# A change to a kernel

A Trainium2 kernel in raw Bass. Each change is traced through the code before it is run; then its result is given, and at the end why.

## The inputs

From the reference program:

~~~python
kernel_name = 'mk_cond_resid_d4_seqx_r2_3bbf1d'
~~~

The reference program's inputs, by name, type and shape:

~~~text
x: float32 [128, 128, 2048]
cond_128: float32 [128, 128]
fside_S_0: float32 [128]
L0_cond_weight: float32 [128, 32, 9]
L0_cond_c_weight: float32 [128, 128]
L1_cond_W0: float32 [128, 128]
L1_cond_b0: float32 [128]
L1_cond_W1: float32 [128, 128]
L1_cond_b1: float32 [128]
L1_cond_W2: float32 [128, 8]
L1_cond_b2: float32 [8]
L1_cond_weight: float32 [8, 128, 128, 1]
L1_cond_bias_k: float32 [8, 128]
L2_cond_weight: float32 [128, 32, 9]
L2_cond_c_weight: float32 [128, 128]
L3_cond_W0: float32 [128, 128]
L3_cond_b0: float32 [128]
L3_cond_W1: float32 [128, 128]
L3_cond_b1: float32 [128]
L3_cond_W2: float32 [128, 8]
L3_cond_b2: float32 [8]
L3_cond_weight: float32 [8, 128, 128, 1]
L3_cond_bias_k: float32 [8, 128]
~~~

## The kernel

This version passes the check below. Lines that stand in the diff are not repeated here, as marked.

~~~python
from contextlib import ExitStack
import concourse.bass as bass
from concourse import mybir
F32 = mybir.dt.float32
ALU = mybir.AluOpType
ACT = mybir.ActivationFunctionType
AX = mybir.AxisListType
P = 128
GROUPS = 4
CG = P // GROUPS
PH = 4
PAR = 2
BLOCK = PH * PAR
BANK = 512
PB = 2
PRODUCTS = 4
ONLY_EVEN, BOTH, SIGNED, ONLY_ODD = range(PRODUCTS)
PROD_ORDER = (BOTH, SIGNED, ONLY_EVEN, ONLY_ODD)
A, B_HALF = 0, 1
def conditioned_layers(nc, x, wide, bias_k, b2, select, experts, expert_rows, conv_w, out):
    B, C, L = x.shape
    PAIRS = B // PB
    EXPERTS = bias_k.shape[0]
    R = L // BLOCK
    ROW = R + 1
    XROW = L + BLOCK
    T = PB * ROW
    HALF = PH * T + 1
    SLICE = P * P // PH
    SETS = SLICE // BANK
    LEAD = 2
    assert C == P and B == P and PB * R == BANK and PAR * R == BANK and PAIRS > 4
    mix_dram = [nc.dram_tensor(f"mix_dram{m}", (B, P * P), F32).ap() for m in range(2)]
    with ExitStack() as ctx:
        def sb(name, shape, dtype=F32):
            return ctx.enter_context(nc.sbuf_tensor(name, shape, dtype))
        def sem(name):
            return ctx.enter_context(nc.semaphore(name))
        xin = sb("xin", [P, PB * XROW])
        x2 = sb("x2", [P, PAR * HALF])
        diff0 = sb("diff0", [P, 4, PH * T])
        diff2 = sb("diff2", [P, 2, PH * T])
        shared = [sb(f"shared{v}", [P, 2, GROUPS, BANK]) for v in range(2)]
        y = [sb(f"y{v}", [P, PAR, GROUPS, PB, R]) for v in range(2)]
        outb = sb("outb", [P, PB, L])
        mixw = [sb(f"mixw{m}", [P, PB, GROUPS, P]) for m in range(2)]
        prod_w = [sb(f"prod_w{v}", [P, PRODUCTS, PH, P]) for v in range(2)]
        bias_table = sb("bias_table", [P, B + 2 * LEAD * PB, 2])
        bias_now = sb("bias_now", [P, (LEAD + 1) * PB, 2])
        wide_sb = sb("wide_sb", [P, wide.shape[1]])
        bias_k_sb = sb("bias_k_sb", [EXPERTS, 2, P])
        select_sb = sb("select_sb", [EXPERTS, EXPERTS, P])
        b2_sb = sb("b2_sb", [1, 2, EXPERTS])
        ones = sb("ones", [1, P])
        hid = [{"h": sb(f"h{m}", [P, P]), "h1": sb(f"h1_{m}", [P, P]), "nmax": sb(f"nmax{m}", [P, 1]),
                "exp": sb(f"exp{m}", [P, EXPERTS]), "sum": sb(f"den{m}", [P, 1]), "inv": sb(f"inv{m}", [P, 1]),
                "att": sb(f"att{m}", [P, EXPERTS]), "att_t": sb(f"att_t{m}", [P, B]),
                "beta": sb(f"beta{m}", [P, B])} for m in range(2)]
# ... lines 59 to 64 stand in the diff
        taps = [x2[:, 0:3 * BANK], shared[1][:].rearrange("p n g c -> p (n g c)")[:, 0:3 * BANK]]
        taps = [t.rearrange("p (d s c) -> p d s c", d=3, s=PH) for t in taps]
        wide_at = [0]
        def field(cols):
            wide_at[0] += cols
            return wide_sb[:, wide_at[0] - cols:wide_at[0]]
        emb_sb, eye_sb, small_eye, fside_sb = field(B), field(P), field(CG), field(1)
        ctx_sb = [field(P) for _ in range(2)]
        par = [{"w0": field(P), "w1": field(P), "w2": field(EXPERTS), "b0": field(1), "b1": field(1)}
# ... lines 74 to 79 stand in the diff
        x2_clear = sem("x2_clear")
        edges_clear = sem("edges_clear")
        rows_loaded = [sem(f"rows_loaded{m}") for m in range(2)]
        experts_loaded = sem("experts_loaded")
        dve_step = sem("dve_step")
        filled = sem("filled")
        mlp_pe = sem("mlp_pe")
        mlp_act = sem("mlp_act")
        max_ready = sem("max_ready")
        att_ready = sem("att_ready")
        att_t_ready = sem("att_t_ready")
        ctx_pe = sem("ctx_pe")
        beta_ready = sem("beta_ready")
        spread_pe = sem("spread_pe")
        scaled_ready = sem("scaled_ready")
# ... lines 95 to 102 stand in the diff
        diff_ready = [sem(f"diff_ready{v}") for v in range(2)]
        conv_done = [sem(f"conv_done{v}") for v in range(2)]
        shared_ready = [sem(f"shared_ready{v}") for v in range(2)]
        sums_taken = [sem(f"sums_taken{v}") for v in range(2)]
        y_ready = [sem(f"y_ready{v}") for v in range(2)]
        mix_loaded = [sem(f"mix_loaded{m}") for m in range(2)]
        mix_done = [sem(f"mix_done{m}") for m in range(2)]
# ... lines 110 to 116 stand in the diff
        def pipeline(eng, step):
            step(0)
            step(1)
            with nc.Fori(2, PAIRS - 2, engines=[eng.engine], hint_back_edge=True) as i:
                step(i)
            for i in range(PAIRS - 2, PAIRS + 2):
                step(i)
        def has_front(i):
            return not (whole(i) and i >= PAIRS)
        def has_middle(i):
            return not (whole(i) and not 1 <= i <= PAIRS)
        def has_back(i):
            return not (whole(i) and i < 2)
        def has_next(i):
            return not (whole(i) and i + 1 >= PAIRS)
        def diff_of(v, kind):
            if v == 0:
                return diff0[:, PROD_ORDER.index(kind)]
            return {BOTH: diff2[:, 0], SIGNED: diff2[:, 1], ONLY_EVEN: diff0[:, 0], ONLY_ODD: diff0[:, 1]}[kind]
        block = ctx.enter_context(nc.Block())
        @block.sync
        def _(sp):
# ... lines 139 to 153 stand in the diff
                src = mix_dram[m].rearrange("b (g i o) -> i b g o", g=GROUPS, i=CG)
# ... lines 155 to 169 stand in the diff
                        sp.wait_ge(out_ready, PB * (i - 2) + b + 1)
                        sp.dma_start(out[PB * (i - 2) + b], outb[:, b, :]).then_inc(out_stored[b], 16)
                    if has_middle(i):
                        sp.wait_ge(mix_done[1], PB * (i - 1))
                        load_mix(1, i - 1)
# ... lines 175 to 181 stand in the diff
            for b in range(PB):
                sp.wait_ge(out_stored[b], 16 * PAIRS)
        @block.gpsimd
        def _(pool):
            for b in range(PB):
# ... lines 187 to 193 stand in the diff
                step[0] += 1
                ins.then_inc(taps_step, 1)
                pool.wait_ge(taps_step, step[0])
            for v in range(2):
                before, middle, after = (taps[v][:, d] for d in range(3))
                w = prod_w[v]
                for s in range(PH):
                    centre = middle[:, s, CG * s:CG * (s + 1)]
                    e = pool.tensor_tensor(centre, centre, small_eye, ALU.add)
                done(e)
                pool.tensor_scalar(middle, middle, 0.5, None, ALU.mult)
                done(pool.tensor_tensor(w[:, ONLY_ODD], before, after, ALU.add))
                done(pool.tensor_scalar(w[:, ONLY_EVEN], w[:, ONLY_ODD], 0.5, None, ALU.mult))
                pool.tensor_tensor(w[:, BOTH], w[:, ONLY_EVEN], middle, ALU.add)
                done(pool.tensor_tensor(w[:, SIGNED], middle, w[:, ONLY_EVEN], ALU.subtract))
                pool.tensor_copy(w[:, ONLY_EVEN], before)
                pool.tensor_scalar(w[:, ONLY_ODD], after, -1.0, None, ALU.mult).then_inc(taps_ready, 1)
            pool.wait_ge(taps_ready, 2)
# ... lines 212 to 218 stand in the diff
            for v in range(2):
                pe.matmul(psum[:, v, 3, 0:B], ctx_sb[v], emb_sb, start=True, stop=True).then_inc(ctx_pe, 1)
# ... lines 221 to 226 stand in the diff
                pe.matmul(psum[:, m, 2, 0:EXPERTS], ones[0:1, 0:B], b2_sb[:, m, :], start=False,
                          stop=True).then_inc(mlp_pe, 1)
            pe.wait_ge(beta_ready, 2)
            for m in range(2):
                pe.wait_ge(att_ready, 1 + m)
                for r in range(PH):
# ... lines 233 to 269 stand in the diff
                    for g in range(GROUPS):
                        at = slice(CG * g, CG * (g + 1))
                        mm = pe.matmul(psum[:, half, g, :], prod_w[v][at, kind, s, :], diff[at, s, :, 0:R],
                                       start=first and s == 0, stop=last and s == PH - 1, skip_group_check=True)
                mm.then_inc(conv_done[v], 1)
            def outer_products(v, n):
                even = diff_of(v, ONLY_EVEN).rearrange("p (s b m) -> p s b m", s=PH, b=PB)
                odd = diff_of(v, ONLY_ODD).rearrange("p (s b m) -> p s b m", s=PH, b=PB)
                lower, upper = slice(0, P // 2), slice(P // 2, P)
                def one_set(kind, diff, half, s, cols, g, stop):
                    at = slice(CG * g, CG * (g + 1))
                    return pe.matmul(psum[cols, half, g, :], prod_w[v][at, kind, s, cols], diff[at, s, :, 0:R],
                                     start=False, stop=stop, skip_group_check=True)
                pe.wait_ge(shared_ready[v], 2 * n + 1)
                for s in (3, 2):
                    for g in range(GROUPS):
                        one_set(ONLY_EVEN, even, A, s, slice(0, P), g, False)
                for s in (0, 1):
                    for g in range(GROUPS):
                        mm = one_set(ONLY_EVEN, even, A, s, lower, g, s == 1)
                    if s == 0:
                        pe.wait_ge(shared_ready[v], 2 * n + 2)
                    else:
                        mm.then_inc(conv_done[v], 1)
                    for g in range(GROUPS):
                        one_set(ONLY_ODD, odd, B_HALF, s + 2, upper, g, False)
                for s in (0, 1):
                    for g in range(GROUPS):
                        mm = one_set(ONLY_ODD, odd, B_HALF, s, slice(0, P), g, s == 1)
                mm.then_inc(conv_done[v], 1)
            def mix(m, half, b):
                for g in range(GROUPS):
                    for r in range(PH):
                        at = slice(CG * r, CG * (r + 1))
                        mm = pe.matmul(psum[:, half, r, :], mixw[m][at, b, g, :], y[m][at, :, g, b, :],
                                       start=g == 0, stop=g == GROUPS - 1)
# ... lines 306 to 321 stand in the diff
                if has_front(i):
                    pe.wait_ge(sums_taken[0], 2 * i + 1)
                elif has_middle(i):
                    pe.wait_ge(x2_ready, PB * PAIRS)
                else:
                    pe.wait_ge(sums_taken[1], 2 * n + 2)
                pe.wait_ge(y_ready[1], 2 * n + 2)
                pe.wait_ge(mix_loaded[1], MIX_LOADS * (n + 1))
                mix(1, A, 0)
                if has_front(i):
                    pe.wait_ge(sums_taken[0], 2 * i + 2)
                mix(1, B_HALF, 1)
            def middle(i):
                n = i - 1
# ... lines 336 to 396 stand in the diff
                    nc.scalar.activation(hid[m][hout][:], psum[:, m, layer, 0:B], ACT.Gelu,
                                         bias=par[m][bias]).then_inc(mlp_act, 1)
            for m in range(2):
# ... lines 400 to 412 stand in the diff
                    if not (whole(n) and n == 0):
                        act.wait_ge(y_ready[v], 2 * n)
                    nc.scalar.copy(shared[v][:, j], psum[:, half, :, :]).then_inc(shared_ready[v], 1)
                for j, half in enumerate((A, B_HALF)):
                    act.wait_ge(conv_done[v], PRODUCTS * n + 3 + j)
                    nc.scalar.copy(y[v][:, j].rearrange("p g b m -> p g (b m)"), psum[:, half, :, :]
                                   ).then_inc(sums_taken[v], 1)
            def step(i):
                if not (whole(i) and i == 0):
                    if has_middle(i):
                        act.wait_ge(x2_ready, PB * i)
                    else:
                        act.wait_ge(out_ready, PB * (i - 2))
                act.wait_ge(bias_ready, 2)
# ... lines 427 to 437 stand in the diff
                        act.wait_ge(mix_done[1], PB * n + b + 1)
                        if not (whole(i) and i == 2):
                            act.wait_ge(out_stored[b], 16 * n)
                        nc.scalar.activation(
                            outb[:, b, :].rearrange("p (m j r) -> p m j r", j=PAR, r=PH),
                            psum[:, b, :, :].rearrange("p r (j m) -> p m j r", j=PAR), ACT.Identity,
                            bias=bias_now[:, b, 1:2]).then_inc(out_ready, 1)
# ... lines 445 to 452 stand in the diff
                    for b in range(PB):
                        act.wait_ge(mix_done[0], PB * i + b + 1)
                        into = x2[:].rearrange("p (j c) -> p j c", j=PAR)[:, :, 0:PH * T]
# ... lines 456 to 461 stand in the diff
            chain = [0]
            def link(ins):
                chain[0] += 1
                ins.then_inc(dve_step, 1)
                dve.wait_ge(dve_step, chain[0])
            def diff_of_xin(n, kinds):
                dve.wait_ge(x_loaded, 16 * PB * (n + 1))
                eighths = xin[:].rearrange("p (m c) -> p c m", c=BLOCK)
                at = [eighths[:, PH * (q % 2):PH * (q % 2 + 1), q // 2:q // 2 + T - 1] for q in range(4)]
                make_diffs(0, at, kinds, lambda kind: diff_of(0, kind).rearrange(
                    "p (s c) -> p s c", s=PH)[:, :, 0:T - 1])
            def diff_of_x2(n, kinds):
                dve.wait_ge(x2_ready, PB * (n + 1))
                size = PH * T - 1
                at = [x2[:, start:start + size] for start in (HALF - 1, 0, HALF, 1)]
                make_diffs(1, at, kinds, lambda kind: diff_of(1, kind)[:, 0:size])
            def make_diffs(v, at, kinds, into):
                for kind in kinds:
                    in0, in1, op = {ONLY_EVEN: (at[0], at[2], ALU.subtract), BOTH: (at[1], at[2], ALU.add),
                                    SIGNED: (at[2], at[1], ALU.subtract), ONLY_ODD: (at[1], at[3], ALU.subtract)}[kind]
                    nc.vector.tensor_tensor(into(kind), in0, in1, op).then_inc(diff_ready[v], 1)
            nc.vector.memset(ones[:], 1.0).then_inc(filled, 1)
            for m in range(2):
# ... lines 485 to 491 stand in the diff
                                        ).then_inc(beta_ready, 1)
            for m in range(2):
                dve.wait_ge(mlp_pe, 5 + m)
                nc.vector.tensor_reduce(hid[m]["nmax"][:], psum[:, m, 2, 0:EXPERTS], AX.X, ALU.max,
                                        negate=True).then_inc(max_ready, 1)
            for m in range(2):
                h = hid[m]
                dve.wait_ge(mlp_act, 5 + m)
                link(nc.vector.reciprocal(h["inv"][:], h["sum"][:]))
                nc.vector.tensor_scalar(h["att"][:], h["exp"][:], h["inv"][:], None, ALU.mult).then_inc(att_ready, 1)
            for m in range(2):
                dve.wait_ge(mlp_pe, 7 + m)
                for r in range(PH):
                    at = slice(CG * r, CG * r + EXPERTS)
# ... lines 506 to 532 stand in the diff
                dve.wait_ge(shared_ready[v], 2 * n + 2)
                dve.wait_ge(sums_taken[v], 2 * n + 1)
                nc.vector.tensor_tensor(flat[:, 0], flat[:, 0], kept[:, 1], ALU.subtract).then_inc(y_ready[v], 1)
                dve.wait_ge(sums_taken[v], 2 * n + 2)
                nc.vector.tensor_tensor(flat[:, 1], flat[:, 1], kept[:, 0], ALU.add).then_inc(y_ready[v], 1)
            def step(i):
                if has_middle(i):
                    diff_of_x2(i - 1, (BOTH, SIGNED))
                    if has_front(i):
                        dve.wait_ge(conv_done[0], PRODUCTS * i + 1)
                    diff_of_x2(i - 1, (ONLY_EVEN,))
                    if has_front(i):
                        dve.wait_ge(conv_done[0], PRODUCTS * i + 2)
                    diff_of_x2(i - 1, (ONLY_ODD,))
# ... lines 547 to 559 stand in the diff
                if has_middle(i):
                    outputs(1, i - 1)
            pipeline(dve, step)
def kernel(x, cond_128, fside_S_0, L0_cond_weight, L0_cond_c_weight, L1_cond_W0, L1_cond_b0, L1_cond_W1, L1_cond_b1,
           L1_cond_W2, L1_cond_b2, L1_cond_weight, L1_cond_bias_k, L2_cond_weight, L2_cond_c_weight, L3_cond_W0,
           L3_cond_b0, L3_cond_W1, L3_cond_b1, L3_cond_W2, L3_cond_b2, L3_cond_weight, L3_cond_bias_k):
    import numpy as np
    import concourse.bacc as bacc
    from concourse.bass_utils import run_bass_kernel_spmd
    nc = bacc.Bacc("TRN2", target_bir_lowering=False, num_devices=1)
    arrays = {}
    def give(name, a):
        a = np.ascontiguousarray(a)
        arrays[name] = a
        return nc.dram_tensor(name, a.shape, mybir.dt.from_np(a.dtype), kind="ExternalInput").ap()
    def blocks(w):
        w = np.asarray(w)
        o, c, k = w.shape
        pad = k // 2
        w = w.reshape(o // c, c, c, k).transpose(0, 2, 3, 1)
        t = np.zeros((o // c, c, 3, 4, 4, c), np.float32)
        for d in range(3):
            for s in range(4):
                for r in range(4):
                    tap = 4 * (d - 1) + s - r + pad
                    if 0 <= tap < k:
                        t[:, :, d, s, r] = w[:, :, tap]
        return t.reshape(o, 3, 4, 4 * c)
    def expert_rows(w, eye):
        w = np.asarray(w)[..., 0].transpose(0, 2, 1)
        return np.concatenate([w, eye[None]], axis=0).reshape(w.shape[0] + 1, -1)
    def expert_matrices(w):
        return np.asarray(w)[..., 0].transpose(2, 0, 1)
    def col(a):
        return np.asarray(a).reshape(-1, 1)
    x = np.asarray(x)
    p = x.shape[1]
    experts = np.asarray(L1_cond_bias_k).shape[0]
    eye = np.eye(p, dtype=np.float32)
    small = np.eye(p // 4, dtype=np.float32)
    wide = [np.asarray(cond_128).T, eye, np.concatenate([small] * 4), col(fside_S_0),
            np.asarray(L0_cond_c_weight).T, np.asarray(L2_cond_c_weight).T,
            L1_cond_W0, L1_cond_W1, L1_cond_W2, col(L1_cond_b0), col(L1_cond_b1),
            L3_cond_W0, L3_cond_W1, L3_cond_W2, col(L3_cond_b0), col(L3_cond_b1)]
    args = {
        "x": give("x", x),
        "wide": give("wide", np.concatenate([np.asarray(a) for a in wide], axis=1)),
        "bias_k": give("bias_k", np.stack([np.asarray(L1_cond_bias_k), np.asarray(L3_cond_bias_k)], axis=1)),
        "b2": give("b2", np.stack([np.asarray(L1_cond_b2), np.asarray(L3_cond_b2)])[None]),
        "select": give("select", np.repeat(np.eye(experts, dtype=np.float32)[:, :, None], p, axis=2)),
        "experts": [give("experts_1", expert_matrices(L1_cond_weight)),
                    give("experts_3", expert_matrices(L3_cond_weight))],
        "expert_rows": [give("expert_rows_1", expert_rows(L1_cond_weight, eye)),
                        give("expert_rows_3", expert_rows(L3_cond_weight, eye))],
        "conv_w": [give("conv_w0", blocks(L0_cond_weight)), give("conv_w2", blocks(L2_cond_weight))],
        "out": nc.dram_tensor("out", x.shape, F32, kind="ExternalOutput").ap(),
    }
    conditioned_layers(nc, **args)
    r = run_bass_kernel_spmd(nc, [arrays], core_ids=[0])
    return r.results[0]["out"]
~~~

## The check

Each version is built for the chip and then run in the instruction-level simulator with its race detector on. The run must end, and the outputs must be finite and agree with the reference within bounds. A version can fail by a data race, a semaphore race, a deadlock, NaN or inf, wrong values, a read of memory that it has not written, or a refusal by the build. The simulator fills memory that was never written with NaN and refuses most reads of bytes that still belong to an earlier tile. The race detector takes semaphore waits and drains, with what follows from them, as order. Queue order serves between TensorE's matmuls and transposes, except in the row-tile case below; on another engine it does not order a compute instruction's write after an earlier compute instruction's read, whatever the distance. It also counts as data races, when nothing orders them, two engines on one PSUM bank and 32-partition quadrant, reads included; two matmuls from different row tiles of one tiling mode into one bank and quadrant; and two Pool instructions in which different Q7 cores both read or both write the same 16 partitions, the cores being counted from each operand's start partition. A wait on an engine's compute instruction covers its earlier compute instructions. Most reads of SBUF or PSUM bytes last written under another tensor's name are refused, padding included.

## Change 1, to the kernel above

~~~diff
--- before.py
+++ after.py
@@ -59,6 +59,7 @@
         psum = ctx.enter_context(nc.psum_tensor("psum", [P, 2, 4, BANK], F32))
         rows = [diff2[:].rearrange("p n c -> p (n c)")[:, 0:SLICE], outb[:].rearrange("p b l -> p (b l)")]
         staging = y[1][:].rearrange("p j g b r -> p j (g b r)").rearrange("p j (r c) -> p j r c", r=PH)
+        late_staging = shared[0][:]
         early = y[0][:].rearrange("p j g b r -> p (j g b r)").rearrange("p (n c) -> p n c", n=4)
         expert_sb = [early[:, m].rearrange("p (k o) -> p k o", k=EXPERTS) for m in range(2)]
         scaled = [early[:, 2 + m].rearrange("p (k b) -> p k b", k=EXPERTS) for m in range(2)]
@@ -74,6 +75,8 @@
                for _ in range(2)]
         assert wide_at[0] == wide.shape[1]
         par_loaded = sem("par_loaded")
+        small_loaded = sem("small_loaded")
+        select_loaded = sem("select_loaded")
         taps_loaded = sem("taps_loaded")
         taps_step = sem("taps_step")
         taps_ready = sem("taps_ready")
@@ -95,8 +98,8 @@
         bias_pe = sem("bias_pe")
         bias_ready = sem("bias_ready")
         agg_pe = sem("agg_pe")
-        agg_act = sem("agg_act")
-        agg_dve = sem("agg_dve")
+        first_taken = sem("first_taken")
+        next_taken = [sem(f"next_taken{v}") for v in range(2)]
         agg_stored = [sem(f"agg_stored{v}") for v in range(2)]
         picked = sem("picked")
         x_loaded = sem("x_loaded")
@@ -110,7 +113,7 @@
         x2_ready = sem("x2_ready")
         out_ready = sem("out_ready")
         out_stored = [sem(f"out_stored{b}") for b in range(PB)]
-        PAR_LOADS = 16 * 4
+        SMALL_LOADS = 16 * 2
         MIX_LOADS = 16 * PH
         def whole(i):
             return isinstance(i, int)
@@ -139,15 +142,18 @@
             def load_x(n):
                 for b in range(PB):
                     sp.dma_start(xin[:, b * XROW + PH:b * XROW + PH + L], x[PB * n + b]).then_inc(x_loaded, 16)
-            def store_agg(m):
+            def store_agg(m, j, source):
+                sp.dma_start(mix_dram[m].rearrange("b (r c) -> b r c", r=PH)[:, :, j * BANK:(j + 1) * BANK],
+                             source).then_inc(agg_stored[j % 2], 16)
+            def store_first():
                 for j in range(SETS):
-                    q = m * SETS + j
-                    if q % 2 == 0:
-                        sp.wait_ge(agg_act, q // 2 + 1)
-                    else:
-                        sp.wait_ge(agg_dve, q // 2 + 1)
-                    sp.dma_start(mix_dram[m].rearrange("b (r c) -> b r c", r=PH)[:, :, j * BANK:(j + 1) * BANK],
-                                 staging[:, q % 2]).then_inc(agg_stored[q % 2], 16)
+                    sp.wait_ge(first_taken, j + 1)
+                    store_agg(0, j, staging[:, j % 2])
+            def store_next(sets, source):
+                for j in sets:
+                    sp.wait_ge(next_taken[j % 2], j // 2 + 1)
+                    store_agg(1, j, source[:, j % 2])
+            def all_stored(m):
                 for v in range(2):
                     sp.wait_ge(agg_stored[v], 16 * (m + 1) * SETS // 2)
             def load_mix(m, n):
@@ -155,15 +161,23 @@
                 for r in range(PH):
                     sp.dma_start(mixw[m][CG * r:CG * (r + 1)], src[:, bass.ds(PB * n, PB)]
                                  ).then_inc(mix_loaded[m], 16)
+            sp.wait_ge(par_loaded, 16)
             load_x(0)
+            store_first()
             sp.wait_ge(diff_ready[0], PRODUCTS)
             load_x(1)
+            all_stored(0)
+            load_mix(0, 0)
             def step(i):
                 if whole(i) and i == 0:
-                    store_agg(0)
-                    load_mix(0, 0)
+                    store_next((0, 1), staging)
+                    sp.wait_ge(mix_done[0], PB)
+                    load_mix(0, 1)
+                    store_next((2, 3), staging)
                 if whole(i) and i == 1:
-                    store_agg(1)
+                    store_next((4, 5), staging)
+                    store_next((6, 7), late_staging)
+                    all_stored(1)
                     load_mix(1, 0)
                 if has_back(i):
                     for b in range(PB):
@@ -175,7 +189,7 @@
                 if not (whole(i) and i + 2 >= PAIRS):
                     sp.wait_ge(diff_ready[0], PRODUCTS * (i + 2))
                     load_x(i + 2)
-                if has_next(i):
+                if has_next(i) and not (whole(i) and i == 0):
                     sp.wait_ge(mix_done[0], PB * (i + 1))
                     load_mix(0, i + 1)
             pipeline(sp, step)
@@ -187,7 +201,7 @@
                 pool.memset(xin[:, b * XROW:b * XROW + PH], 0.0)
                 e = pool.memset(xin[:, b * XROW + PH + L:(b + 1) * XROW], 0.0)
             e.then_inc(edges_clear, 1)
-            pool.wait_ge(par_loaded, PAR_LOADS)
+            pool.wait_ge(par_loaded, 16)
             pool.wait_ge(taps_loaded, 32)
             step = [0]
             def done(ins):
@@ -212,7 +226,7 @@
             pool.memset(x2[:], 0.0).then_inc(x2_clear, 1)
         @block.tensor
         def _(pe):
-            pe.wait_ge(par_loaded, PAR_LOADS)
+            pe.wait_ge(par_loaded, 16)
             pe.wait_ge(filled, 1)
             for m in range(2):
                 pe.matmul(psum[:, m, 0, 0:B], par[m]["w0"], emb_sb, start=True, stop=True).then_inc(mlp_pe, 1)
@@ -221,6 +235,7 @@
             for m in range(2):
                 pe.wait_ge(mlp_act, 1 + m)
                 pe.matmul(psum[:, m, 1, 0:B], par[m]["w1"], hid[m]["h"][:], start=True, stop=True).then_inc(mlp_pe, 1)
+            pe.wait_ge(small_loaded, SMALL_LOADS)
             for m in range(2):
                 pe.wait_ge(mlp_act, 3 + m)
                 pe.matmul(psum[:, m, 2, 0:EXPERTS], hid[m]["h1"][:], par[m]["w2"], start=True, stop=False)
@@ -233,37 +248,41 @@
                     mm = pe.matmul(psum[CG * r:CG * r + EXPERTS, m, 3, 0:B], hid[m]["att"][:], eye_sb,
                                    start=True, stop=True)
                 mm.then_inc(mlp_pe, 1)
-            for m in range(2):
-                pe.wait_ge(att_t_ready, 1 + m)
+            def spread(m):
+                if m == 0:
+                    pe.wait_ge(select_loaded, 16)
+                else:
+                    pe.wait_ge(scaled_ready, 1)
                 for k in range(EXPERTS):
-                    mm = pe.matmul(psum[:, m, k // 4, B * (k % 4):B * (k % 4 + 1)], select_sb[:, k, :],
+                    mm = pe.matmul(psum[:, B_HALF, k // 4, B * (k % 4):B * (k % 4 + 1)], select_sb[:, k, :],
                                    hid[m]["att_t"][0:EXPERTS, :], start=True, stop=True)
                 mm.then_inc(spread_pe, 1)
             def fold_bias(m):
+                if m == 0:
+                    pe.wait_ge(experts_loaded, 32)
                 pe.wait_ge(scaled_ready, m + 1)
-                pe.wait_ge(experts_loaded, 32)
-                into = psum[:, m, 2, 0:B]
+                into = psum[:, B_HALF, 2, B * m:B * (m + 1)]
                 for k in range(EXPERTS):
                     pe.matmul(into, expert_sb[m][:, k, :], scaled[m][:, k, :], start=k == 0, stop=False)
                 pe.matmul(into, eye_sb, hid[m]["beta"][:], start=False, stop=False)
                 pe.matmul(into, bias_k_sb[:, m, :], hid[m]["att_t"][0:EXPERTS, :], start=False, stop=True
                           ).then_inc(bias_pe, 1)
-            for m in range(2):
-                fold_bias(m)
-            def aggregate(m):
-                pe.wait_ge(rows_loaded[m], 16 * PH)
-                for j in range(SETS):
-                    q = m * SETS + j
-                    if j >= 2:
-                        if q % 2 == 0:
-                            pe.wait_ge(agg_act, q // 2)
-                        else:
-                            pe.wait_ge(agg_dve, q // 2)
-                    for r in range(PH):
-                        mm = pe.matmul(psum[:, q % 2, r, :], hid[m]["att_t"][CG * r:CG * r + EXPERTS + 1, :],
-                                       rows[m][CG * r:CG * r + EXPERTS + 1, j * BANK:(j + 1) * BANK],
-                                       start=True, stop=True)
-                    mm.then_inc(agg_pe, 1)
+            def aggregate(m, j, half):
+                for r in range(PH):
+                    mm = pe.matmul(psum[:, half, r, :], hid[m]["att_t"][CG * r:CG * r + EXPERTS + 1, :],
+                                   rows[m][CG * r:CG * r + EXPERTS + 1, j * BANK:(j + 1) * BANK],
+                                   start=True, stop=True)
+                mm.then_inc(agg_pe, 1)
+            pe.wait_ge(att_t_ready, 2)
+            pe.wait_ge(rows_loaded[0], 16 * PH)
+            for j in range(SETS):
+                if j >= 1:
+                    pe.wait_ge(first_taken, j)
+                aggregate(0, j, A)
+                if j in (0, 2):
+                    spread(j // 2)
+                if j in (4, 6):
+                    fold_bias((j - 4) // 2)
             def product(v, kind, half, first, last):
                 diff = diff_of(v, kind).rearrange("p (s b m) -> p s b m", s=PH, b=PB)
                 for s in range(PH):
@@ -306,16 +325,24 @@
                 mm.then_inc(mix_done[m], 1)
             def front(i):
                 if whole(i) and i == 0:
-                    pe.wait_ge(bias_ready, 2)
+                    pe.wait_ge(first_taken, SETS)
+                elif whole(i) and i == 1:
+                    pe.wait_ge(next_taken[0], 2)
                 else:
                     pe.wait_ge(x2_ready, PB * (i - 1) + 1)
-                pe.wait_ge(diff_ready[0], PRODUCTS * i + 3)
+                pe.wait_ge(diff_ready[0], PRODUCTS * i + (1 if whole(i) and i < 2 else 3))
                 pe.wait_ge(taps_ready, 1)
                 product(0, BOTH, A, True, False)
-                if not (whole(i) and i == 0):
+                if whole(i) and i == 0:
+                    pe.wait_ge(bias_ready, 2)
+                elif whole(i) and i == 1:
+                    pe.wait_ge(next_taken[1], 2)
+                else:
                     pe.wait_ge(x2_ready, PB * (i - 1) + 2)
-                pe.wait_ge(diff_ready[0], PRODUCTS * i + 4)
+                pe.wait_ge(diff_ready[0], PRODUCTS * i + (2 if whole(i) and i < 2 else 4))
                 product(0, SIGNED, B_HALF, True, False)
+                if whole(i) and i < 2:
+                    pe.wait_ge(diff_ready[0], PRODUCTS * i + 4)
                 outer_products(0, i)
             def last(i):
                 n = i - 2
@@ -336,61 +363,73 @@
                 if has_back(i):
                     pe.wait_ge(out_ready, PB * (i - 2) + 1)
                 else:
-                    pe.wait_ge(sums_taken[0], 2 * i + 1)
+                    pe.wait_ge(next_taken[0], 3)
                 pe.wait_ge(diff_ready[1], PRODUCTS * n + 1)
                 pe.wait_ge(taps_ready, 2)
                 product(1, BOTH, A, True, False)
                 if has_back(i):
                     pe.wait_ge(out_ready, PB * (i - 2) + 2)
                 else:
-                    pe.wait_ge(sums_taken[0], 2 * i + 2)
+                    pe.wait_ge(next_taken[1], 3)
                 pe.wait_ge(diff_ready[1], PRODUCTS * n + 2)
                 product(1, SIGNED, B_HALF, True, False)
                 pe.wait_ge(diff_ready[1], PRODUCTS * n + 4)
                 outer_products(1, n)
             def first_mix(i):
-                if whole(i) and i == 0:
-                    pe.wait_ge(agg_act, SETS // 2)
-                    pe.wait_ge(agg_dve, SETS // 2)
+                if whole(i) and i < 2:
+                    pe.wait_ge(next_taken[0], 3 * i + 1)
                 else:
                     pe.wait_ge(sums_taken[1], 2 * (i - 1) + 1)
                 pe.wait_ge(y_ready[0], 2 * i + 2)
                 pe.wait_ge(mix_loaded[0], MIX_LOADS * (i + 1))
                 mix(0, A, 0)
-                if not (whole(i) and i == 0):
+                if whole(i) and i < 2:
+                    pe.wait_ge(next_taken[1], 3 * i + 1)
+                else:
                     pe.wait_ge(sums_taken[1], 2 * (i - 1) + 2)
                 mix(0, B_HALF, 1)
+            def two_more(j, released, count):
+                if j == 0:
+                    pe.wait_ge(rows_loaded[1], 16 * PH)
+                pe.wait_ge(released, count + 1)
+                aggregate(1, j, A)
+                pe.wait_ge(released, count + 2)
+                aggregate(1, j + 1, B_HALF)
             def step(i):
                 if has_front(i):
                     front(i)
-                if whole(i) and i <= 1:
-                    pe.wait_ge(sums_taken[0], 2 * i + 2)
-                    aggregate(i)
-                if whole(i) and i == 1:
-                    pe.wait_ge(agg_act, SETS)
-                    pe.wait_ge(agg_dve, SETS)
+                if whole(i) and i < 2:
+                    two_more(4 * i, sums_taken[0], 2 * i)
                 if has_back(i):
                     last(i)
                 if has_middle(i):
                     middle(i)
+                if whole(i) and i == 1:
+                    two_more(6, sums_taken[1], 0)
                 if has_front(i):
                     first_mix(i)
+                if whole(i) and i == 0:
+                    two_more(2, x2_ready, 0)
             pipeline(pe, step)
         @block.scalar
         def _(act):
             act.dma_start(wide_sb[:], wide).then_inc(par_loaded, 16)
-            act.dma_start(bias_k_sb[:], bias_k).then_inc(par_loaded, 16)
-            act.dma_start(b2_sb[:], b2).then_inc(par_loaded, 16)
-            act.dma_start(select_sb[:], select).then_inc(par_loaded, 16)
+            act.dma_start(b2_sb[:], b2).then_inc(small_loaded, 16)
+            act.dma_start(bias_k_sb[:], bias_k).then_inc(small_loaded, 16)
+            for r in range(PH):
+                act.dma_start(rows[0][CG * r:CG * r + EXPERTS + 1, :],
+                              expert_rows[0][:, r * SLICE:(r + 1) * SLICE]).then_inc(rows_loaded[0], 16)
+            act.dma_start(select_sb[:], select).then_inc(select_loaded, 16)
+            for m in range(2):
+                act.dma_start(expert_sb[m], experts[m]).then_inc(experts_loaded, 16)
             for v in range(2):
                 act.dma_start(taps[v], conv_w[v]).then_inc(taps_loaded, 16)
-            for m in range(2):
-                act.dma_start(expert_sb[m], experts[m]).then_inc(experts_loaded, 16)
-            for m in range(2):
-                for r in range(PH):
-                    act.dma_start(rows[m][CG * r:CG * r + EXPERTS + 1, :],
-                                  expert_rows[m][:, r * SLICE:(r + 1) * SLICE]).then_inc(rows_loaded[m], 16)
-            act.wait_ge(par_loaded, PAR_LOADS)
+            for r in range(PH):
+                act.dma_start(rows[1][CG * r:CG * r + EXPERTS + 1, :],
+                              expert_rows[1][:, r * SLICE:(r + 1) * SLICE]).then_inc(rows_loaded[1], 16)
+            act.wait_ge(filled, 1)
+            nc.scalar.activation(hid[0]["nmax"][0:1, :], ones[0:1, 0:1], ACT.Gelu)
+            act.wait_ge(par_loaded, 16)
             for layer, (bias, hout) in enumerate((("b0", "h"), ("b1", "h1"))):
                 for m in range(2):
                     act.wait_ge(mlp_pe, 2 * layer + m + 1)
@@ -400,13 +439,20 @@
                 act.wait_ge(max_ready, 1 + m)
                 nc.scalar.activation(hid[m]["exp"][:], psum[:, m, 2, 0:EXPERTS], ACT.Exp, bias=hid[m]["nmax"][:],
                                      accum_out=hid[m]["sum"][:]).then_inc(mlp_act, 1)
-            def stage_agg(m):
-                for j in range(0, SETS, 2):
-                    q = m * SETS + j
-                    act.wait_ge(agg_pe, q + 1)
-                    if q >= 2:
-                        act.wait_ge(agg_stored[0], 16 * (q // 2))
-                    nc.scalar.copy(staging[:, 0], psum[:, q % 2, :, :]).then_inc(agg_act, 1)
+            for j in range(SETS):
+                act.wait_ge(agg_pe, j + 1)
+                if j >= 2:
+                    act.wait_ge(agg_stored[j % 2], 16 * (j // 2))
+                nc.scalar.copy(staging[:, j % 2], psum[:, A, :, :]).then_inc(first_taken, 1)
+            def stage_next(j):
+                act.wait_ge(agg_pe, SETS + j + 1)
+                if j == 6:
+                    act.wait_ge(y_ready[0], 4)
+                    into = late_staging[:, 0]
+                else:
+                    act.wait_ge(agg_stored[0], 16 * (SETS + j) // 2)
+                    into = staging[:, 0]
+                nc.scalar.copy(into, psum[:, A, :, :]).then_inc(next_taken[0], 1)
             def take_sums(v, n):
                 for j, half in enumerate((A, B_HALF)):
                     act.wait_ge(conv_done[v], PRODUCTS * n + 1 + j)
@@ -427,11 +473,9 @@
                 nc.scalar.copy(bias_now[:], bias_table[:, bass.ds(PB * i, (LEAD + 1) * PB), :]).then_inc(picked, 1)
                 act.wait_ge(picked, i + 1)
                 if has_front(i):
-                    if whole(i) and i == 0:
-                        act.wait_ge(taps_ready, 2)
                     take_sums(0, i)
                 if whole(i) and i <= 1:
-                    stage_agg(i)
+                    stage_next(4 * i)
                 if has_back(i):
                     n = i - 2
                     for b in range(PB):
@@ -445,8 +489,10 @@
                 if has_middle(i):
                     if whole(i) and i == 1:
                         for j in range(2):
-                            act.wait_ge(agg_stored[j], 16 * SETS)
+                            act.wait_ge(agg_stored[j], 16 * (SETS - 1))
                     take_sums(1, i - 1)
+                    if whole(i) and i == 1:
+                        stage_next(6)
                 if has_front(i):
                     if whole(i) and i == 0:
                         act.wait_ge(x2_clear, 1)
@@ -456,6 +502,11 @@
                         into = into.rearrange("p j (r b m) -> p j r b m", r=PH, b=PB)[:, :, :, b, 0:R]
                         nc.scalar.activation(into, psum[:, b, :, :].rearrange("p r (j m) -> p j r m", j=PAR),
                                              ACT.Identity, bias=bias_now[:, 2 * PB + b, 0:1]).then_inc(x2_ready, 1)
+                if whole(i) and i == 0:
+                    stage_next(2)
+                if whole(i) and i == 1:
+                    for j in range(2):
+                        act.wait_ge(agg_stored[j], 16 * SETS)
             pipeline(act, step)
         @block.vector
         def _(dve):
@@ -485,7 +536,7 @@
                 link(nc.vector.memset(hid[m]["att_t"][:], 1.0))
             nc.vector.memset(bias_table[:, 0:LEAD * PB, :], 0.0)
             link(nc.vector.memset(bias_table[:, LEAD * PB + B:, :], 0.0))
-            dve.wait_ge(par_loaded, PAR_LOADS)
+            dve.wait_ge(par_loaded, 16)
             for v in range(2):
                 dve.wait_ge(ctx_pe, v + 1)
                 nc.vector.tensor_scalar(hid[v]["beta"][:], psum[:, v, 3, 0:B], fside_sb, None, ALU.add
@@ -506,27 +557,31 @@
                     last_one = nc.vector.tensor_copy(hid[m]["att_t"][at, :], psum[at, m, 3, 0:B])
                 last_one.then_inc(att_t_ready, 1)
             dve.wait_ge(beta_ready, 2)
-            for m in range(2):
+            def scale_beta(m):
                 dve.wait_ge(spread_pe, m + 1)
                 for k in range(EXPERTS):
                     last_one = nc.vector.tensor_tensor(scaled[m][:, k, :],
-                                                       psum[:, m, k // 4, B * (k % 4):B * (k % 4 + 1)],
+                                                       psum[:, B_HALF, k // 4, B * (k % 4):B * (k % 4 + 1)],
                                                        hid[m]["beta"][:], ALU.mult)
                 last_one.then_inc(scaled_ready, 1)
+            dve.wait_ge(experts_loaded, 32)
+            scale_beta(0)
             dve.wait_ge(edges_clear, 1)
-            diff_of_xin(0, (ONLY_EVEN, ONLY_ODD, BOTH))
+            diff_of_xin(0, (BOTH, SIGNED))
+            scale_beta(1)
+            diff_of_xin(0, (ONLY_EVEN, ONLY_ODD))
             for m in range(2):
                 dve.wait_ge(bias_pe, m + 1)
-                nc.vector.tensor_copy(bias_table[:, LEAD * PB:LEAD * PB + B, m], psum[:, m, 2, 0:B]
+                nc.vector.tensor_copy(bias_table[:, LEAD * PB:LEAD * PB + B, m], psum[:, B_HALF, 2, B * m:B * (m + 1)]
                                       ).then_inc(bias_ready, 1)
-            diff_of_xin(0, (SIGNED,))
-            def stage_agg(m):
-                for j in range(1, SETS, 2):
-                    q = m * SETS + j
-                    dve.wait_ge(agg_pe, q + 1)
-                    if q >= 2:
-                        dve.wait_ge(agg_stored[1], 16 * (q // 2))
-                    nc.vector.tensor_copy(staging[:, 1], psum[:, q % 2, :, :]).then_inc(agg_dve, 1)
+            def stage_next(j):
+                dve.wait_ge(agg_pe, SETS + j + 1)
+                if j == 7:
+                    into = late_staging[:, 1]
+                else:
+                    dve.wait_ge(agg_stored[1], 16 * ((SETS + j) // 2))
+                    into = staging[:, 1]
+                nc.vector.tensor_copy(into, psum[:, B_HALF, :, :]).then_inc(next_taken[1], 1)
             def outputs(v, n):
                 flat = y[v][:].rearrange("p j g b m -> p j (g b m)")
                 kept = shared[v][:].rearrange("p j g c -> p j (g c)")
@@ -547,13 +602,20 @@
                 if has_front(i):
                     outputs(0, i)
                 if whole(i) and i <= 1:
-                    stage_agg(i)
-                if has_next(i):
+                    stage_next(4 * i + 1)
+                if whole(i) and i == 0:
+                    dve.wait_ge(conv_done[0], PRODUCTS)
+                    diff_of_xin(1, (BOTH, SIGNED))
+                    stage_next(3)
+                    diff_of_xin(1, (ONLY_EVEN, ONLY_ODD))
+                elif has_next(i):
                     dve.wait_ge(conv_done[0], PRODUCTS * i + 4)
                     diff_of_xin(i + 1, (ONLY_EVEN, ONLY_ODD))
                     if has_middle(i):
                         dve.wait_ge(conv_done[1], PRODUCTS * i - 1)
                     diff_of_xin(i + 1, (BOTH,))
+                    if whole(i) and i == 1:
+                        stage_next(7)
                     if has_middle(i):
                         dve.wait_ge(conv_done[1], PRODUCTS * i)
                     diff_of_xin(i + 1, (SIGNED,))
~~~

### Trace

1. The diff, in order.
- New name `late_staging = shared[0]`. New semaphores `small_loaded`, `select_loaded`, `first_taken`, `next_taken[0..1]`; `agg_act` and `agg_dve` go.
- SP: `store_first`, `store_next`, `all_stored`. Stores 0-3 of set m=1 and `load_mix(0, 1)` move into step 0, stores 4-7 into step 1.
- PE: `spread` and `fold_bias` move into `psum[:, B_HALF]`, between the eight `aggregate(0, j, A)`. `front`, `middle` and `first_mix` get new waits, and `two_more` is added.
- ACT: load order, a warm-up Gelu, `first_taken` copies, `stage_next` for even j; the `taps_ready` wait is removed.
- DVE: `scale_beta`, a new order of xin diffs, bias copies from B_HALF bank 2, `stage_next` for odd j.

2. Sizes. B = P = 128, BANK = 512, R = 256, SLICE = 4096, SETS = 8. A quarter of y[0] is 1024 words, so EXPERTS = 8. `spread` therefore fills banks 0 and 1 of B_HALF, and `fold_bias` uses bank 2.

3. Loads. The wide table is the only need of the first matmuls, and `par_loaded` 16 covers it. b2 and bias_k are first read after `small_loaded` 32, the select table after `select_loaded` 16, the expert matrices after `experts_loaded` 32. Each of these waits asks for the full total of its semaphore, so partial counts cannot satisfy it.

4. Warm-up. ACT reads `ones` after `filled` 1 and writes nmax partition 0. DVE rewrites nmax after `mlp_pe` 5, which PE issues after `mlp_act` 3, a later ACT instruction. The write-after-write is ordered.

5. Does aggregation into half A hit earlier readers? `pe.wait_ge(att_t_ready, 2)` covers all DVE reads of both halves, and DVE had waited on `mlp_act` 6, so the ACT Exp reads are covered too. Each later j waits `first_taken` j before overwriting A.

6. Is `spread(1)` safe on banks 0 and 1? It waits `scaled_ready` 1, which comes after DVE's last read for m=0. `scale_beta(1)` then reads banks 0 and 1 while `fold_bias(0)` may write bank 2. Different banks, so no clash.

7. Bank 2 of B_HALF: `into = psum[:, B_HALF, 2, B * m:B * (m + 1)]`. m=0 takes columns 0-127 and m=1 columns 128-255, both in one 2 KiB bank and over all four quadrants. The earlier code used `psum[:, m, 2, 0:B]`, separate banks. DVE does `dve.wait_ge(bias_pe, m + 1)` and then copies. For m=0 it may start once `fold_bias(0)` (j=4) has finished. What holds `fold_bias(1)` (j=6) back until that copy is done?

8. PE's waits between the two are `first_taken` 5 and 6 (ACT copies of half A) and `scaled_ready` 2. The last is raised by `scale_beta(1)`, which precedes the bias copy on DVE. ACT's first-set copies wait only `agg_pe` and `agg_stored`; SP's stores wait only `first_taken`. None leads to `bias_ready`. PE first waits on `bias_ready` in `front(0)`, after the loop. In the other direction, the m=0 copy waits only `bias_pe` 1, not 2.

9. So the DVE read of bank 2, columns 0-127, and the nineteen... correction: the ten matmuls of `fold_bias(1)` (eight experts, eye, bias_k) are unordered. Disjoint columns do not help: the Trainium skill's PSUM page says that any two engines on one bank and quadrant collide, whatever the address. Clearing written-bits with `start` on m=1 does not harm the finished m=0 data; the conflict is the fault.

10. Set m=1 in step 0. `two_more(0, ...)` waits `sums_taken[0]` 1 and 2. `stage_next(0)` waits `agg_pe` 9 and `agg_stored[0]` 64; `stage_next(1)` waits 10 and 64. `first_mix(0)` waits `next_taken` 1 on each half. `two_more(2)` waits `x2_ready` 1 and 2, and the copies wait 80. Each store is issued only after its own copy, so no later DMA can fill an earlier count.

11. Diff order. n=0 and n=1 run BOTH, SIGNED, EVEN, ODD, and `front` waits 1, 2, 4, then 5, 6, 8. For n=2, made in DVE step 1, the order is EVEN, ODD, BOTH, SIGNED, and the loop waits +3 and +4. These agree.

12. Deadlock in steps 0 and 1? SP issues stores 0 and 1, waits `mix_done[0]` 2, loads the next mix, then stores 2 and 3. PE raises `mix_done[0]` before `two_more(2)`. DVE's `stage_next(3)` needs `agg_pe` 12 and store 1, both ahead of it. In step 1, PE runs front, sets 4 and 5, middle, sets 6 and 7, and the first mix. `take_sums(1, 0)` supplies `sums_taken[1]` 1 and 2; it waits `agg_stored` 112 = 64 + 48, met by stores 0-5. No cycle.

13. Late staging. ACT waits `y_ready[0]` 4 before writing `shared[0][:, 0]`. DVE's set 7 writes half 1, which its own `outputs(0, 1)` read earlier. Queue order alone would not do, but `middle(1)` waits `next_taken[1]` 3, a later DVE instruction, and `agg_pe` 16 follows it, so the path closes. ACT waits `agg_stored` 128 on both before step 2 rewrites shared[0].

14. The removed ACT `taps_ready` 2 guarded no byte of shared[0] or y[0]. taps[1] lies in shared[1], whose first ACT write follows PE's `taps_ready` 2 in `middle(1)`.

15. Weighing. Staging, late staging and the counters hold up in the printed lines. The single open pair is step 9: the bias copy for m=0 against `fold_bias(1)` in B_HALF bank 2. A detector that goes by semaphore order should report it whatever the timing, and early, before any output could be compared. The forecast is a data race in PSUM.

Verdict before the run: it fails with a data race (chance of passing: 8 in 100).

### Result

The version failed with a data race.

~~~text
PsumBankConflict: PSUM bank conflict (core 0): PE WRITE(psum) and the earlier DVE READ(psum) both use PSUM bank 6, partitions 0-31, and nothing orders them: the earlier instruction is DVE instruction #42 and engine PE is only synchronized with DVE instructions through #39.
Prior Instruction I-1913 : DVE TensorCopy wait:S[bias_pe]>=1 out=[dt.float32@bias_table_set+8:[[272, 128], [2, 128]]] in=[dt.float32@psum_set+3072:[[4096, 128], [1, 128]]]  update:S[bias_ready]++1
Current Instruction I-366 :  PE Matmult wait:S[scaled_ready]>=2 out=[dt.float32@psum_set+3200:[[4096, 128], [1, 128]]] in=[dt.float32@y0_set+3072:[[4096, 128], [1, 128]], dt.float32@y0_set+1024:[[4096, 128], [1, 128]]] start_tensor_calc=True stop_tensor_calc=False tile_size=(128, 128) tile_position=(0, 0) 
~~~

## Trying a fix

Step 9 found this pair. The DVE TensorCopy at `psum_set+3072` (half B_HALF, bank 2, column 0) is the copy for m=0, and the PE Matmult at `+3200`, 128 words on, opens `fold_bias(1)`. Both are in bank 6. Each m needs its own bank, as it had before the change.

~~~diff
--- before.py
+++ after.py
@@ -262,5 +262,5 @@
                     pe.wait_ge(experts_loaded, 32)
                 pe.wait_ge(scaled_ready, m + 1)
-                into = psum[:, B_HALF, 2, B * m:B * (m + 1)]
+                into = psum[:, B_HALF, 2 + m, 0:B]
                 for k in range(EXPERTS):
                     pe.matmul(into, expert_sb[m][:, k, :], scaled[m][:, k, :], start=k == 0, stop=False)
@@ -573,5 +573,5 @@
             for m in range(2):
                 dve.wait_ge(bias_pe, m + 1)
-                nc.vector.tensor_copy(bias_table[:, LEAD * PB:LEAD * PB + B, m], psum[:, B_HALF, 2, B * m:B * (m + 1)]
+                nc.vector.tensor_copy(bias_table[:, LEAD * PB:LEAD * PB + B, m], psum[:, B_HALF, 2 + m, 0:B]
                                       ).then_inc(bias_ready, 1)
             def stage_next(j):
~~~

`fold_bias(1)` moves to bank 3 of B_HALF, bank 7, away from the copy for m=0. `spread` fills only banks 0 and 1; the earlier DVE reads of bank 3 end before `att_t_ready` 2, and `front(0)` waits `bias_ready` 2 before its SIGNED product overwrites the half. No semaphore count or space total changes. The remaining risk is a second fault, in the later staging or in left-out lines, that the early stop hid; the recounted totals speak against it. Chance of passing: 86 in 100.

The patched version passed the check.

The run confirms that bank 7 is free for the m=1 group and that no second fault shows in the simulator; it was not run on a chip. The patch cures the fault, adds no wait and keeps the overlap, at the price of one more bank in use. "Each m needs its own bank" is too strong: `pe.wait_ge(bias_ready, 1)` before `fold_bias(1)` would also order the pair. So would `dve.wait_ge(bias_pe, 2)` before the copy for m=0.

## Why change 1 failed

The deciding rule is in the PSUM page of the Trainium skill: two engines on one bank and quadrant conflict even on disjoint columns. Before the change `psum[:, m, 2, 0:B]` kept the groups in separate banks. A chip can be harmed when the accesses overlap: the page reports an error status and mostly wrong data for colliding reads. How often they would overlap here was not measured.

The trace in hindsight. The forecast was right. Steps 7 to 9 decided it, and they hold: the shared bank, PE's waits listed one by one, and the copy left unordered. Step 1 is wrong on a side point: `load_mix(0, 1)` already stood at the end of step 0 and all of set m=1's stores in step 1, so only stores 0-3 change step. The failing run stopped at this conflict, so it settles none of the later steps. The patched version keeps the staging, store order and waits of steps 10 to 14 and passed, which supports their conclusions for the simulator.

To carry over. When a change moves two PSUM results from separate banks into columns of one bank, check that waits order the copy out of the first against the second group's matmuls, in either direction, wherever both touch the same 32-partition quadrant; disjoint columns give no protection.
